# Filler matmuls to keep the PE array clocked up before the one-expert mixture and before the dispatched mixture, with the filler helper moved to module level

A Trainium2 kernel in raw Bass, reviewed for correctness before it was run.

## The reference

~~~python
import numpy as np
import jax
import jax.numpy as jnp
def _softmax(x, axis=-1):
    return jax.nn.softmax(x, axis=axis)
def _gelu(x):
    return jax.nn.gelu(x, approximate=True)
def _silu(x):
    return jax.nn.silu(x)
def _sigmoid(x):
    return jax.nn.sigmoid(x)
def _layernorm(x, axis=-1, eps=1e-05):
    m = jnp.mean(x, axis=axis, keepdims=True)
    v = jnp.var(x, axis=axis, keepdims=True)
    return (x - m) / jnp.sqrt(v + eps)
def _scatter_add(tgt, idx, src, axis=0):
    return tgt.at[idx].add(src)
def _segment_sum(src, seg, n):
    return jax.ops.segment_sum(src, seg, n)
kernel_name = 'mk_seq_postln_d2_jaxref_r8_584bde'
def setup_inputs(seed: int=0):
    np.random.seed(seed)
    _w = jnp.asarray
    def _L0_attn_setup():
        import jax, jax.numpy as jnp
        import numpy as np
        N_EMBD = 128
        N_HEAD = 16
        HEAD_DIM = N_EMBD // N_HEAD
        ROPE_THETA = 10000.0
        def _rope_cos_sin(seq_len, dim, dtype):
            inv_freq = 1.0 / ROPE_THETA ** (jnp.arange(0, dim, 2, dtype=jnp.float32) / dim)
            ang = jnp.arange(seq_len, dtype=jnp.float32)[:, None] * inv_freq[None, :]
            cos = jnp.concatenate([jnp.cos(ang), jnp.cos(ang)], axis=-1).astype(dtype)
            sin = jnp.concatenate([jnp.sin(ang), jnp.sin(ang)], axis=-1).astype(dtype)
            return (cos, sin)
        def _rotate_half(t):
            d = t.shape[-1] // 2
            return jnp.concatenate([-t[..., d:], t[..., :d]], axis=-1)
        key = jax.random.key(seed)
        k1, k2, k3 = jax.random.split(key, 3)
        B, S = (2, 256)
        x = jax.random.normal(k1, (B, S, N_EMBD), dtype=jnp.float32)
        w_qkv = jax.random.normal(k2, (N_EMBD, 3 * N_EMBD), dtype=jnp.float32) * (1.0 / np.sqrt(N_EMBD))
        w_out = jax.random.normal(k3, (N_EMBD, N_EMBD), dtype=jnp.float32) * (1.0 / np.sqrt(N_EMBD))
        return {'x': x, 'w_qkv': w_qkv, 'w_out': w_out}
    _L0_attn_in = _L0_attn_setup()
    def _L0_ffn_setup():
        import jax, jax.numpy as jnp
        import numpy as np
        B, S, H, E = (2, 1024, 128, 8)
        SCALE = 0.5
        key = jax.random.key(seed)
        k1, k2 = jax.random.split(key)
        x = jax.random.normal(k1, (B, S, H), dtype=jnp.float32)
        gate_w = jax.random.normal(k2, (E, H), dtype=jnp.float32) * 0.02
        coeff = SCALE * (1.0 + 0.05 * jnp.arange(E, dtype=jnp.float32))
        expert_w = coeff[:, None, None] * jnp.eye(H, dtype=jnp.float32)
        return {'x': x, 'gate_w': gate_w, 'expert_w': expert_w}
    _L0_ffn_in = _L0_ffn_setup()
    def _L1_attn_setup():
        import jax, jax.numpy as jnp
        import numpy as np
        D_MODEL = 128
        N_HEADS = 16
        WINDOW = 64
        GLOBAL_RATIO = 0.1
        HEAD_DIM = D_MODEL // N_HEADS
        NEG_INF = -1000000000.0
        B, L = (1, 256)
        key = jax.random.key(seed)
        ks = jax.random.split(key, 6)
        x = jax.random.normal(ks[0], (B, L, D_MODEL), jnp.float32)
        s = 1.0 / np.sqrt(D_MODEL)
        def lin(k):
            k1, k2 = jax.random.split(k)
            W = jax.random.uniform(k1, (D_MODEL, D_MODEL), jnp.float32, -s, s)
            b = jax.random.uniform(k2, (D_MODEL,), jnp.float32, -s, s)
            return (W, b)
        Wq, bq = lin(ks[1])
        Wk, bk = lin(ks[2])
        Wv, bv = lin(ks[3])
        Wo, bo = lin(ks[4])
        n_global = max(1, int(L * GLOBAL_RATIO))
        global_indices = jnp.sort(jax.random.randint(ks[5], (n_global,), 0, L))
        return dict(x=x, Wq=Wq, bq=bq, Wk=Wk, bk=bk, Wv=Wv, bv=bv, Wo=Wo, bo=bo, global_indices=global_indices)
    _L1_attn_in = _L1_attn_setup()
    def _L1_ffn_setup():
        import jax, jax.numpy as jnp
        import numpy as np
        NEG_INF = -1e+30
        def _moe_forward(x, router_w, router_b, w1, b1, w2, b2, top_k=2):
            B, S, D = x.shape
            E = router_w.shape[1]
            logits = jnp.einsum('bsd,de->bse', x, router_w) + router_b
            top_vals, top_idx = jax.lax.top_k(logits, top_k)
            keep = jax.nn.one_hot(top_idx, E, dtype=logits.dtype).sum(-2) > 0
            sparse_logits = jnp.where(keep, logits, NEG_INF)
            gating = jax.nn.softmax(sparse_logits, axis=-1)
            xf = x.reshape(-1, D)
            gf = gating.reshape(-1, E)
            h = jax.nn.relu(jnp.einsum('td,edh->eth', xf, w1) + b1[:, None, :])
            y = jnp.einsum('eth,ehd->etd', h, w2) + b2[:, None, :]
            out = jnp.einsum('etd,te->td', y, gf)
            return out.reshape(B, S, D)
        key = jax.random.key(seed)
        ks = jax.random.split(key, 5)
        B, S, D, E, H = (2, 256, 128, 8, 512)
        scale = 0.02
        return {'x': jax.random.normal(ks[0], (B, S, D), dtype=jnp.float32), 'router_w': jax.random.normal(ks[1], (D, E), dtype=jnp.float32) * scale, 'router_b': jnp.zeros((E,), dtype=jnp.float32), 'w1': jax.random.normal(ks[2], (E, D, H), dtype=jnp.float32) * scale, 'b1': jnp.zeros((E, H), dtype=jnp.float32), 'w2': jax.random.normal(ks[3], (E, H, D), dtype=jnp.float32) * scale, 'b2': jnp.zeros((E, D), dtype=jnp.float32)}
    _L1_ffn_in = _L1_ffn_setup()
    _d = {'L0_attn_x': _L0_attn_in['x'], 'L0_attn_w_qkv': _L0_attn_in['w_qkv'], 'L0_attn_w_out': _L0_attn_in['w_out'], 'L0_ffn_gate_w': _L0_ffn_in['gate_w'], 'L0_ffn_expert_w': _L0_ffn_in['expert_w'], 'L1_attn_Wq': _L1_attn_in['Wq'], 'L1_attn_bq': _L1_attn_in['bq'], 'L1_attn_Wk': _L1_attn_in['Wk'], 'L1_attn_bk': _L1_attn_in['bk'], 'L1_attn_Wv': _L1_attn_in['Wv'], 'L1_attn_bv': _L1_attn_in['bv'], 'L1_attn_Wo': _L1_attn_in['Wo'], 'L1_attn_bo': _L1_attn_in['bo'], 'L1_attn_global_indices': _L1_attn_in['global_indices'], 'L1_ffn_router_w': _L1_ffn_in['router_w'], 'L1_ffn_router_b': _L1_ffn_in['router_b'], 'L1_ffn_w1': _L1_ffn_in['w1'], 'L1_ffn_b1': _L1_ffn_in['b1'], 'L1_ffn_w2': _L1_ffn_in['w2'], 'L1_ffn_b2': _L1_ffn_in['b2']}
    _x0 = _d['L0_attn_x']
    _d['L0_attn_x'] = jax.random.normal(jax.random.fold_in(jax.random.key(seed), 1), (16, 256, 128), dtype=_x0.dtype)
    del _x0
    return _d
def reference(L0_attn_x, L0_attn_w_qkv, L0_attn_w_out, L0_ffn_gate_w, L0_ffn_expert_w, L1_attn_Wq, L1_attn_bq, L1_attn_Wk, L1_attn_bk, L1_attn_Wv, L1_attn_bv, L1_attn_Wo, L1_attn_bo, L1_attn_global_indices, L1_ffn_router_w, L1_ffn_router_b, L1_ffn_w1, L1_ffn_b1, L1_ffn_w2, L1_ffn_b2):
    def _L0_attn_ref(x, w_qkv, w_out):
        import jax, jax.numpy as jnp
        import numpy as np
        N_EMBD = 128
        N_HEAD = 16
        HEAD_DIM = N_EMBD // N_HEAD
        ROPE_THETA = 10000.0
        def _rope_cos_sin(seq_len, dim, dtype):
            inv_freq = 1.0 / ROPE_THETA ** (jnp.arange(0, dim, 2, dtype=jnp.float32) / dim)
            ang = jnp.arange(seq_len, dtype=jnp.float32)[:, None] * inv_freq[None, :]
            cos = jnp.concatenate([jnp.cos(ang), jnp.cos(ang)], axis=-1).astype(dtype)
            sin = jnp.concatenate([jnp.sin(ang), jnp.sin(ang)], axis=-1).astype(dtype)
            return (cos, sin)
        def _rotate_half(t):
            d = t.shape[-1] // 2
            return jnp.concatenate([-t[..., d:], t[..., :d]], axis=-1)
        B, S, E = x.shape
        H, D = (N_HEAD, HEAD_DIM)
        qkv = x @ w_qkv
        q, k, v = jnp.split(qkv, 3, axis=-1)
        q = q.reshape(B, S, H, D).transpose(0, 2, 1, 3)
        k = k.reshape(B, S, H, D).transpose(0, 2, 1, 3)
        v = v.reshape(B, S, H, D).transpose(0, 2, 1, 3)
        cos, sin = _rope_cos_sin(S, D, x.dtype)
        q = q * cos + _rotate_half(q) * sin
        k = k * cos + _rotate_half(k) * sin
        scale = 1.0 / np.sqrt(D)
        scores = jnp.einsum('bhqd,bhkd->bhqk', q, k) * scale
        causal = jnp.tril(jnp.ones((S, S), dtype=bool))
        scores = jnp.where(causal[None, None], scores, jnp.float32(-jnp.inf).astype(scores.dtype))
        attn = jax.nn.softmax(scores, axis=-1)
        out = jnp.einsum('bhqk,bhkd->bhqd', attn, v)
        out = out.transpose(0, 2, 1, 3).reshape(B, S, E)
        return out @ w_out
    def _L0_ffn_ref(x, gate_w, expert_w):
        import jax, jax.numpy as jnp
        import numpy as np
        B, S, H, E = (2, 1024, 128, 8)
        SCALE = 0.5
        scores = jnp.einsum('bsh,eh->bse', x, gate_w)
        chosen = jnp.argmax(scores, axis=-1)
        onehot = jax.nn.one_hot(chosen, gate_w.shape[0], dtype=x.dtype)
        expert_out = jnp.einsum('bsh,efh->bsef', x, expert_w)
        return x + jnp.einsum('bsef,bse->bsf', expert_out, onehot)
    def _L1_attn_ref(x, Wq, bq, Wk, bk, Wv, bv, Wo, bo, global_indices):
        import jax, jax.numpy as jnp
        import numpy as np
        D_MODEL = 128
        N_HEADS = 16
        WINDOW = 64
        GLOBAL_RATIO = 0.1
        HEAD_DIM = D_MODEL // N_HEADS
        NEG_INF = -1000000000.0
        B, L = (1, 256)
        Bb, Ll, Dm = x.shape
        H, Dh = (N_HEADS, HEAD_DIM)
        scale = 1.0 / jnp.sqrt(jnp.float32(Dh))
        Q = (x @ Wq.T + bq).reshape(Bb, Ll, H, Dh)
        K = (x @ Wk.T + bk).reshape(Bb, Ll, H, Dh)
        V = (x @ Wv.T + bv).reshape(Bb, Ll, H, Dh)
        half = WINDOW // 2
        W = WINDOW + 1
        pos = jnp.arange(Ll)[:, None] + jnp.arange(-half, half + 1)[None, :]
        valid = (pos >= 0) & (pos < Ll)
        posc = jnp.clip(pos, 0, Ll - 1)
        Kw = K[:, posc]
        Vw = V[:, posc]
        s_loc = jnp.einsum('blhd,blwhd->bhlw', Q, Kw) * scale
        s_loc = jnp.where(valid[None, None], s_loc, NEG_INF)
        a_loc = jax.nn.softmax(s_loc, axis=-1)
        local = jnp.einsum('bhlw,blwhd->blhd', a_loc, Vw)
        Kg = K[:, global_indices]
        Vg = V[:, global_indices]
        s_g = jnp.einsum('blhd,bghd->bhlg', Q, Kg) * scale
        a_g = jax.nn.softmax(s_g, axis=-1)
        glob = jnp.einsum('bhlg,bghd->blhd', a_g, Vg)
        out = 0.7 * local + 0.3 * glob
        return out.reshape(Bb, Ll, Dm) @ Wo.T + bo
    def _L1_ffn_ref(x, router_w, router_b, w1, b1, w2, b2):
        import jax, jax.numpy as jnp
        import numpy as np
        NEG_INF = -1e+30
        def _moe_forward(x, router_w, router_b, w1, b1, w2, b2, top_k=2):
            B, S, D = x.shape
            E = router_w.shape[1]
            logits = jnp.einsum('bsd,de->bse', x, router_w) + router_b
            top_vals, top_idx = jax.lax.top_k(logits, top_k)
            keep = jax.nn.one_hot(top_idx, E, dtype=logits.dtype).sum(-2) > 0
            sparse_logits = jnp.where(keep, logits, NEG_INF)
            gating = jax.nn.softmax(sparse_logits, axis=-1)
            xf = x.reshape(-1, D)
            gf = gating.reshape(-1, E)
            h = jax.nn.relu(jnp.einsum('td,edh->eth', xf, w1) + b1[:, None, :])
            y = jnp.einsum('eth,ehd->etd', h, w2) + b2[:, None, :]
            out = jnp.einsum('etd,te->td', y, gf)
            return out.reshape(B, S, D)
        return _moe_forward(x, router_w, router_b, w1, b1, w2, b2, top_k=2)
    x = L0_attn_x
    x = _layernorm(x + _L0_attn_ref(x, L0_attn_w_qkv, L0_attn_w_out), axis=-1)
    x = _layernorm(x + _L0_ffn_ref(x, L0_ffn_gate_w, L0_ffn_expert_w), axis=-1)
    x = _layernorm(x + _L1_attn_ref(x, L1_attn_Wq, L1_attn_bq, L1_attn_Wk, L1_attn_bk, L1_attn_Wv, L1_attn_bv, L1_attn_Wo, L1_attn_bo, L1_attn_global_indices), axis=-1)
    x = _layernorm(x + _L1_ffn_ref(x, L1_ffn_router_w, L1_ffn_router_b, L1_ffn_w1, L1_ffn_b1, L1_ffn_w2, L1_ffn_b2), axis=-1)
    return x
_drawn_inputs = setup_inputs
def setup_inputs(seed=0):
    import zlib
    import numpy as np
    out = dict(_drawn_inputs(seed))
    spreads = {'L1_ffn_router_b': (0.0, 0.1), 'L1_ffn_b1': (0.0, 0.355), 'L1_ffn_b2': (0.0, 0.1)}
    factors = {'L0_ffn_gate_w': 8.0,
     'L1_attn_Wq': 3.03,
     'L1_attn_bq': 8.0,
     'L1_attn_Wk': 3.084,
     'L1_attn_bk': 8.0}
    for name, (base, spread) in spreads.items():
        noise = np.random.default_rng([zlib.crc32(name.encode()), seed]).standard_normal(out[name].shape)
        drawn = base * np.exp(spread * noise) if base else spread * noise
        out[name] = jnp.asarray(drawn.astype(out[name].dtype))
    for name, factor in factors.items():
        out[name] = (out[name] * factor).astype(out[name].dtype)
    return out
~~~

## The kernel before

This version passed the check below.

Parts that the change does not touch are left out, as marked.

~~~python
from contextlib import ExitStack
import numpy as np
import concourse.bass as bass
from concourse import mybir
F32 = mybir.dt.float32
F32R = mybir.dt.float32r
I32 = mybir.dt.int32
ALU = mybir.AluOpType
ACT = mybir.ActivationFunctionType
AX = mybir.AxisListType
P = 128
D = 128
S = 256
B = 16
NT = B * S // P
DH = 8
SCALE = float(DH) ** -0.5
EPS = 1e-5
HALF = 32
WIN = P + HALF
NG = 25
NGE = 26
WG = NGE + WIN
KW = 2 * NGE + S
BIG = -1e30
W_LOCAL, W_GLOBAL = 0.7, 0.3
E = 8
TOKENS = B * S
BLOCK = 512
BLOCKS = 2 * TOKENS // BLOCK + E - 1
XW = D + 2
C_GOAL, C_WEIGHT = D, D + 1
REGION = TOKENS + BLOCK
SPARE = BLOCKS - 2 * TOKENS // BLOCK
XR_ROWS = E * REGION + SPARE * BLOCK
class Attention:
    def __init__(self, name, local, sem, passed, earlier=None):
# ... lines 38 to 68 left out
        if local:
# ... lines 70 to 75 left out
            self.route, self.e2_done, self.id_done = s("route"), s("e2_done"), s("id_done")
            self.sent = [s("sent0"), s("sent1")]
            self.steps = 22
class There:
# ... lines 80 to 82 left out
        self.scores = inner or 0 <= i < B
        self.late = inner or 1 <= i <= B
        self.finish = inner or 2 <= i <= B + 1
        self.pass2 = [self.late if j < 3 else self.scores for j in range(4)]
        self.inner = inner
        self.first = not inner and i == -1
        self.pair = inner or 4 <= i <= B + 3
    def max_step(self, j):
        return self.late if j == 0 else self.scores
def iterations(eng, local, body):
    if local:
        for i in range(-1, B + 4):
            body(i, i % 2, There(i, False))
        return
    for i in (-1, 0, 1):
        body(i, i % 2, There(i, False))
    with eng.Fori(2, B - 3, 2) as i:
        body(i, 0, There(i, True))
        body(i + 1, 1, There(i, True))
    for i in range(B - 2, B + 2):
        body(i, i % 2, There(i, False))
def ring_of(i):
    return i // 2 % 2
def sent_before(i):
    return 128 * ((i // 2 - 2) // 2)
def wait(eng, sem, value):
    if not isinstance(value, int) or value > 0:
        eng.wait_ge(sem, value)
def wait_apart(eng, passed, sem, value):
    if not isinstance(value, int) or value > 0:
        eng.wait_ge(sem, value).then_inc(passed, 1)
def local_items(u):
    return range(3 * u, min(3 * u + 3, 8))
ROUNDS = (("pj0", "og", "mx0", "ont", "mx1", "y", "q1", "xt", "mx3"),
          ("rp", "ot", "pj1", "rt", "q0", "vg", "rl", "mx2", "k0", "k1", "kg"))
MX_BANK = (0, 0, 1, 0)
def attention_pe(pe, L, T, W):
    def turn(out, in_):
        return pe.transpose(out, in_, T.ident[:])
    def turn_exact(out, in_):
        return pe.transpose(out.bitcast(F32R), in_, T.identr[:])
    def in_iteration(name, i, p, th):
        if name in ("og", "vg", "kg", "rt", "rl", "rp") and not L.local:
            return False
        if name in ("rt", "rl", "rp"):
            return th.pair and p == (name == "rp")
        if name in ("ot", "og", "ont", "y"):
            return th.finish
        if name[:2] == "mx":
            return th.max_step(int(name[2]))
        return th.scores if name == "vg" else th.turn_x if name == "xt" else th.prep
    def bank_read(name, i, p, th):
        bank = ROUNDS[name in ROUNDS[1]]
        before = [(x, i, p, th) for x in bank[:bank.index(name)]]
        if th.inner:
            before = [(x, i - 1, 1 - p, th) for x in bank] + before
        else:
            before = [(x, k, k % 2, There(k, False)) for k in range(-1, i) for x in bank] + before
        before = [x for x in before if in_iteration(*x)]
        if not before:
            return
        last, k, _, _ = before[-1]
        if last in ("rt", "rl", "rp"):
            signal, value = {"rt": (L.rt_kept, k - 2), "rl": (L.route, L.steps // 2 * (k - 4) + 1),
                             "rp": (L.route, L.steps // 2 * (k - 5) + 16)}[last]
            wait(pe, signal, value)
            return
        signal, value = {
            "ot": (L.on_done, k - 1), "og": (L.on_done, k - 1), "ont": (L.ot_kept, k - 1), "y": (L.r_done, k - 1),
            "mx0": (L.mx_kept, 4 * k), "mx1": (L.mx_kept, 4 * k + 1), "mx2": (L.mx_kept, 4 * k + 2),
            "mx3": (L.mx_kept, 4 * k + 3), "pj0": (L.pj_kept, 2 * k + 3), "pj1": (L.pj_kept, 2 * k + 4),
            "q0": (L.q_kept, 2 * k + 3), "q1": (L.q_kept, 2 * k + 4), "k0": (L.k_kept, 2 * k + 3),
            "k1": (L.k_kept, 2 * k + 4), "xt": (L.xt_kept, k + 3),
            "vg": (L.vg_kept if L.local else None, k + 1), "kg": (L.kg_kept if L.local else None, k + 2)}[last]
        wait(pe, signal, value)
    def body(i, p, th):
# ... lines 159 to 189 left out
        def round_pj(tau):
            bank_read(f"pj{tau}", i, p, th)
            pe.wait_ge(L.xt_kept, i + 2)
            m = pe.matmul(T.mi[tau][:, 0:3 * D], T.xt[:, tau * P:(tau + 1) * P], W.qkv[:], start=True, stop=True)
            m.then_inc(L.pj_done, 1)
        def round_ont():
# ... lines 196 to 200 left out
        def round_y():
            bank_read("y", i, p, th)
            pe.wait_ge(L.ot_kept, fin + 1)
            for tau in range(2):
                m = pe.matmul(T.mi[0][:, tau * P:(tau + 1) * P], T.ot[:, tau * P:(tau + 1) * P], W.out[:],
                              start=tau == 0, stop=True, skip_group_check=True)
            m.then_inc(L.y_done, 1)
        def round_mx(j):
# ... lines 209 to 215 left out
        def round_stack(keys, tau):
            name = f"{'qk'[keys]}{tau}"
            bank_read(name, i, p, th)
            pe.wait_ge(L.ts_done, 2 * (i + 1) + tau + 1)
            bank = T.mi[name in ROUNDS[1]]
            for t in range(4):
                m = turn_exact(bank[:, t * P:(t + 1) * P],
                               T.tsr[:, tau, (4 * keys + t) * P:(4 * keys + t + 1) * P])
            m.then_inc(L.sk_done, 1)
        def round_kg():
            bank_read("kg", i, p, th)
            pe.wait_ge(L.ts_done, 2 * (i + 1) + 2)
            for t in range(4):
                for kt in range(2):
                    m = pe.matmul(T.mi[1][:, t * 32:t * 32 + NGE], T.tsr[:, kt, (4 + t) * P:(5 + t) * P],
                                  T.pick[:, kt, :], start=t == 0 and kt == 0, stop=kt == 1, skip_group_check=True)
            m.then_inc(L.kg_done, 1)
        def round_rt():
            bank_read("rt", i, p, th)
            pe.wait_ge(L.xs_in, 16 * (i - 2))
            for a in range(4):
                m = turn(T.mi[1][:, a * P:(a + 1) * P], T.xs[ring_of(i)][:, 0, a, 0:D])
            m.then_inc(L.rt_done, 2)
        def round_rl():
            bank_read("rl", i, p, th)
            pe.wait_ge(L.rt_kept, i - 2)
            for a in range(4):
                m = pe.matmul(T.mi[1][:, a * E:(a + 1) * E], T.xrt[:, a * P:(a + 1) * P], W.router[:],
                              start=a == 0, stop=True, skip_group_check=True)
            m.then_inc(L.rl_done, 2)
        def round_rp():
            bank_read("rp", i, p, th)
            pe.wait_ge(L.route, L.steps // 2 * (i - 5) + 14)
            m = pe.matmul(T.mi[1][:, 0:4 * E], T.tri[:], T.both[:, :, :].rearrange("p a e -> p (a e)"),
                          start=True, stop=True, skip_group_check=True)
            for a in range(4):
                m = pe.matmul(T.mi[1][:, (a + 1) * E:5 * E], T.ones[:],
                              T.both[:, a:a + 1, :].to_broadcast([P, 4 - a, E]),
                              start=False, stop=True, skip_group_check=True)
            m.then_inc(L.rp_done, 2)
        def keep_array_busy():
            wait(pe, L.red_done, L.units * (4 * i + 3) + 3)
            for _ in range(4):
                pe.matmul(T.s1[0][:, 0:P], T.ident[:], T.ident[:], start=True, stop=True)
        def pass1(j, u):
            unit = L.units * (4 * i + j) + u
            bank = T.s1[u % L.ring1]
            if u == 0 and j == 0:
                pe.wait_ge(L.k_kept, 2 * i + 2)
                if L.local:
                    pe.wait_ge(L.kg_kept, i + 1)
            if u == 0:
                pe.wait_ge(L.q_in[j], L.q_base + 16 * i + 16)
            wait(pe, L.red_done, unit - L.ring1 + 1)
            q, k = T.qs[p][j], T.ks[p]
            if L.local:
                for c in range(2):
                    tau, t = divmod(2 * u + c, 4)
                    lo = tau * (KW - WG)
                    m = pe.matmul(bank[:, c * WG:(c + 1) * WG], q[:, t, tau * P:(tau + 1) * P],
                                  k[:, t, lo:lo + WG], start=c == 0, stop=True, skip_group_check=True)
            elif u == 0:
                for t in range(4):
                    m = pe.matmul(bank[:, t * P:(t + 1) * P], q[:, t, 0:P], k[:, t, NGE:NGE + P],
                                  start=t == 0, stop=True, skip_group_check=True)
            else:
                for c in range(2):
                    t = 2 * (u - 1) + c
                    m = pe.matmul(bank[:, c * S:(c + 1) * S], q[:, t, P:S], k[:, t, NGE:NGE + S],
                                  start=c == 0, stop=True, skip_group_check=True)
            m.then_inc(L.p1_done, 1)
        def pass2(j, u):
            js = (j + 1) % 4
            par, batch = (n, i - 1) if j < 3 else (p, i)
            unit = L.units * (4 * i + j - 3) + u
            bank = T.s2[u % 2 if L.local else (j + u) % 2]
            if u == 0:
                pe.wait_ge(L.mrow[js], L.q_base + 16 * batch + 16)
            wait_apart(pe, L.passed, L.exp_done, unit - L.ring2 + 1)
            q, k = T.qs[par][js], T.ks[par]
            if L.local and u == 3:
                for t in range(4):
                    m = pe.matmul(bank[32 * t:32 * t + 32, 0:S], T.kg[par][:, t, :], q[:, t, :].bitcast(F32),
                                  start=True, stop=True)
            elif L.local:
                for c, item in enumerate(local_items(u)):
                    kt, t = divmod(item, 4)
                    lo = kt * (S - WIN)
                    m = pe.matmul(bank[:, c * WIN:(c + 1) * WIN], k[:, t, NGE + kt * P:NGE + (kt + 1) * P],
                                  q[:, t, lo:lo + WIN], start=c == 0, stop=True, skip_group_check=True)
            elif u == 0:
                for t in range(4):
                    m = pe.matmul(bank[:, t * P:(t + 1) * P], k[:, t, NGE + P:NGE + S], q[:, t, P:S],
                                  start=t == 0, stop=True, skip_group_check=True)
            else:
                for c in range(2):
                    t = 2 * (u - 1) + c
                    m = pe.matmul(bank[:, c * S:(c + 1) * S], k[:, t, NGE:NGE + P], q[:, t, :],
                                  start=c == 0, stop=True, skip_group_check=True)
            m.then_inc(L.p2_done, 1)
        def pv(j, part):
# ... lines 317 to 322 left out
            if part == 2:
# ... lines 324 to 326 left out
                m = pe.matmul(T.og[:, r * S:(r + 1) * S], T.vgb[n][:, j, :], pb[:, 3, 0:S],
                              start=j == 0, stop=False, skip_group_check=True)
            elif L.local:
                pe.wait_ge(L.masked, 4 * step + 3 + part)
                flat = pb[:, :, :].rearrange("p u c -> p (u c)")
                for t in range(4):
                    item = 4 * part + t
                    lo = r * S + part * (S - WIN)
                    m = pe.matmul(T.ov[32 * t:32 * t + 32, lo:lo + WIN], T.vb[n][:, part, j, t, :],
                                  flat[:, item * WIN:(item + 1) * WIN],
                                  start=j == 0 and part == 0, stop=False, skip_group_check=True)
            else:
                pe.wait_ge(L.masked, 3 * step + 3)
                for t in range(4):
                    if part == 0:
                        m = pe.matmul(T.ov[32 * t:32 * t + 32, r * S:(r + 1) * S], T.vb[n][:, 0, j, t, :],
                                      pb[:, 1 + t // 2, t % 2 * S:(t % 2 + 1) * S],
                                      start=j == 0, stop=False, skip_group_check=True)
                    else:
                        m = pe.matmul(T.ov[32 * t:32 * t + 32, r * S + P:(r + 1) * S], T.vb[n][:, 1, j, t, :],
                                      pb[:, 0, t * P:(t + 1) * P],
                                      start=False, stop=False, skip_group_check=True)
            if part == L.kept:
                m.then_inc(L.pv_done, 1)
# ... lines 351 to 354 left out
                if th.scores:
                    pass1(j, u)
                if j == 0 and u == 0 and in_iteration("rp", i, p, th):
                    round_rp()
                if j in (0, 1) and u == 0 and th.prep:
                    round_pj(j)
                if j == 0 and u == 1 and th.finish:
                    round_ot()
                if j == 0 and u == 2 and th.finish and L.local:
                    round_og()
                if j == 1 and u == (1 if L.local else 0) and th.finish:
                    round_ont()
                if j == 1 and u == 2 and in_iteration("rt", i, p, th):
                    round_rt()
                if j == 2 and u == 1 and L.local and th.scores:
                    round_vg()
                if j == 2 and u == 2 and in_iteration("rl", i, p, th):
                    round_rl()
                if j == 2 and u == 0 and th.finish:
                    round_y()
                if j == 3 and u in (0, 2) and th.prep:
                    round_stack(1, u // 2)
                if j == 3 and u == 0 and th.turn_x:
                    round_xt(i + 2, p)
                if u == L.units - 1 and th.max_step(j) and not (L.local and j == 0):
                    round_mx(j)
                if th.pass2[j]:
                    pass2(j, u)
                if th.late and u > 0:
                    pv(j, u - 1)
            if j in (1, 2) and th.prep:
                round_stack(0, j - 1)
            if L.local and j == 0 and th.max_step(j):
                round_mx(j)
        if L.local and th.prep:
            round_kg()
            keep_array_busy()
    iterations(pe, L.local, body)
def attention_act(act, L, T, W):
    def body(i, p, th):
        n = 1 - p
        fin = i - 2
        def keep_pv():
            act.wait_ge(L.pv_done, 4 * fin + 4)
            if not (isinstance(i, int) and i == 2):
                act.wait_ge(L.ot_done, L.kept * fin)
            act.copy(T.ovs[:, :, :], T.ov[:, :].rearrange("p (r q) -> p r q", r=2)).then_inc(L.ov_kept, 1)
            if L.local:
                act.copy(T.ogs[:, :, :], T.og[:, :].rearrange("p (r q) -> p r q", r=2)).then_inc(L.ov_kept, 1)
        def keep_xt(batch):
            act.wait_ge(L.xt_done, batch + 1)
            wait(act, L.pj_done, 2 * batch)
            act.copy(T.xt[:, :], T.mi[0][:, 0:S]).then_inc(L.xt_kept, 1)
        def keep_mx(j):
            js = (j + 3) % 4
            batch = i - 1 if j == 0 else i
            act.wait_ge(L.mx_done, 4 * i + j)
            wait(act, L.mrow[js], L.q_base + 16 * batch)
            rows = 4 * L.parts
            act.copy(T.mt[js][0:rows, :], T.mi[MX_BANK[j]][0:rows, 0:S]).then_inc(L.mx_kept, 1)
        def split_hi(tau):
            act.wait_ge(L.sum_done, 2 * (i + 1) + tau + 1)
            wait(act, L.sk_done, 4 * (i + 1))
            if L.local:
                wait(act, L.kg_done, i + 1)
            ts = T.tsr[:, tau, :].rearrange("p (h c d) -> p h c d", h=32, d=DH)
            rq = T.rq[:, tau, :].rearrange("p (h o d) -> p h o d", h=32, o=1)
            act.copy(ts[:, 0:16, 0:3:2, :], rq[:, 0:16].to_broadcast([P, 16, 2, DH]))
            act.copy(ts[:, 16:32, 0:2, :], rq[:, 16:32].to_broadcast([P, 16, 2, DH])).then_inc(L.hi_done, 1)
        def keep_ot():
            act.wait_ge(L.ont_done, fin + 1)
            wait(act, L.y_done, fin)
            act.copy(T.ot[:, :], T.mi[0][:, 0:S]).then_inc(L.ot_kept, 1)
# ... lines 428 to 436 left out
        def exp(j, u):
            step = 4 * i + j - 3
            pb = T.p[(j + 1) % 2]
            bank = T.s2[u % 2 if L.local else (j + u) % 2]
            cols = (S if u == 3 else len(local_items(u)) * WIN) if L.local else 512
            act.wait_ge(L.p2_done, L.units * step + u + 1)
            if u == 0:
                wait(act, L.pv_done, step - 1)
            lo = 3 * WIN * u if L.local and u < 3 else 512 * u
            act.activation(pb[:, :, :].rearrange("p u c -> p (u c)")[:, lo:lo + cols], bank[:, 0:cols], ACT.Exp,
                           scale=SCALE).then_inc(L.exp_done, 1)
        def keep_rt():
# ... lines 449 to 481 left out
def attention_dve(dve, L, T, W, x_all_in=None):
    def body(i, p, th):
# ... lines 484 to 551 left out
        def maxima(j, u):
            step = 4 * i + j
            bank = T.s1[u % L.ring1]
            if u == 0:
                wait(dve, L.msp_done, step - 1)
# ... lines 557 to 560 left out
            if L.local:
                for c in range(2):
                    item = 2 * u + c
                    lo = c * WG + (0 if item // 4 else NGE)
                    masked_maximum(item, bank[:, lo:lo + WIN], T.band[:, item // 4, :])
                lo = 0 if u < 2 else WIN
                m = dve.tensor_reduce(T.nm[:, j % 2, 1, 2 * u:2 * u + 2],
                                      bank[:, 0:2 * WG].rearrange("p (h k) -> p h k", k=WG)[:, :, lo:lo + NG],
                                      AX.X, ALU.max, negate=True)
            elif u == 0:
                for t in range(4):
                    m = masked_maximum(t, bank[:, t * P:(t + 1) * P], T.causal[:, P:S])
            else:
                for c in range(2):
                    m = masked_maximum(2 + 2 * u + c, bank[:, c * S:(c + 1) * S], T.causal[:, :])
            m.then_inc(L.red_done, 1)
        def residual():
# ... lines 578 to 631 left out
        def positions():
            dve.wait_ge(L.rp_done, i - 3)
            count = T.count[:, :].rearrange("p (o e) -> p o e", o=1)
            dve.tensor_tensor(T.pos[:, :, :], T.mi[1][:, 0:4 * E].rearrange("p (a e) -> p a e", e=E),
                              count.to_broadcast([P, 4, E]), ALU.add).then_inc(L.route, 1)
            dve.wait_ge(L.route, at + 15)
            dve.tensor_tensor(T.count[:, :], T.count[:, :], T.mi[1][:, 4 * E:5 * E], ALU.add).then_inc(L.route, 1)
        def places():
            dve.wait_ge(L.route, at + 15)
# ... lines 641 to 646 left out
            dve.wait_ge(L.route, at + 18)
            wait(dve, L.sent[ring_of(i)], sent_before(i))
            dve.tensor_copy(T.placei[ring_of(i)][:, :], T.place[:, :]).then_inc(L.route, 1)
        def weights_of_choices():
# ... lines 651 to 696 left out
def attention_pool(pool, L, T, W):
    def body(i, p, th):
# ... lines 699 to 775 left out
        def token_numbers():
            q = ring_of(i)
            wait(pool, L.sent[q], sent_before(i))
            pool.tensor_copy(T.xs[q][:, :, :, C_GOAL].bitcast(I32), T.tok[:, :, 2 * (i - 4):2 * (i - 2)]).then_inc(L.id_done, 1)
        def send(pair, first, last):
            q = ring_of(pair)
            for c in range(first, last):
# ... lines 783 to 786 left out
                pool.indirect_dma_start(
                    T.xr[:, :], bass.IndirectOffsetOnAxis(ap=T.placei[q][:, c:c + 1], axis=0), T.xs[q][:, c // 4, c % 4, :],
                    None).then_inc(L.sent[q], 16)
        def send_some(j):
            if p == 0 and i > 5:
# ... lines 792 to 823 left out
def attention_sp(sp, L, T, W, behind_first=None):
    def body(i, p, th):
# ... lines 826 to 835 left out
        def gather_pair():
            sp.wait_ge(L.x_out, 2 * (i - 2))
            wait(sp, L.sent[ring_of(i)], sent_before(i))
            for choice in range(2):
                sp.dma_start(T.xs[ring_of(i)][:, choice, :, 0:D],
# ... lines 841 to 859 left out
HID = 512
HC = HID // P
G4 = 4
GT = G4 * P
GROUPS = NT // G4
# ... lines 865 to 949 left out
def spread_gates(pe, M, T, g, p, e):
# ... lines 951 to 953 left out
    pe.matmul(T.gb[e % 2][:, :], T.sel[:, e * P:(e + 1) * P], T.gt[p][:, :],
              start=True, stop=True).then_inc(M.g_done, 1)
def keep_gates(act, M, T, g, p):
    act.wait_ge(M.gt_done, g + 1)
# ... lines 958 to 1074 left out
def one_expert_dve(dve, M, T, x_from):
# ... lines 1076 to 1080 left out
    def body(g, p):
        for e in range(E):
            dve.wait_ge(M.g_done, E * g + e + 1)
            wait(dve, M.y_done, E * g + e - 3)
            dve.tensor_tensor(T.xm[e % 4], T.xt4[p][:, :], T.gb[e % 2][:, :], ALU.mult).then_inc(M.xm_done, 1)
            if e == 3 and has_next(g):
                route(g + 1)
# ... lines 1088 to 1110 left out
WRING, XRING, YRING = 4, 6, 3
PLAN = 14
STEPS = BLOCKS * HC
BY_VECTOR = (0, 2, 4, 6)
# ... lines 1115 to 1134 left out
def plan_blocks(dve, M, Z, L):
# ... lines 1136 to 1141 left out
    dve.wait_ge(L.route, L.steps * B // 2)
    dve.tensor_copy(Z.table[:, 2 * BLOCKS:2 * BLOCKS + E], Z.count[:, :]).then_inc(M.plan, 1)
    dve.tensor_tensor(Z.used[:, :], Z.count[:, :], Z.region[:, :], ALU.subtract).then_inc(M.plan, 1)
    dve.wait_ge(M.plan, 2)
    dve.tensor_tensor(grid(Z.cmp[:, :]), column(Z.used[:, :], E), grid(Z.steps[:, :]), ALU.is_gt).then_inc(M.plan, 1)
# ... lines 1147 to 1177 left out
def all_scattered(eng, M):
    for r in range(YRING):
        eng.wait_ge(M.scattered[r], 64 * len(range(r, BLOCKS, YRING)))
def dispatched_sp(sp, M, Z, sent, out):
    def weights(b):
        r = b % WRING
# ... lines 1184 to 1202 left out
    for q in range(2):
        sp.wait_ge(sent[q], 16 * NT)
    tokens(0)
    for b in range(1, BLOCKS):
# ... lines 1207 to 1215 left out
def dispatched_pe(pe, M, Z):
# ... lines 1217 to 1229 left out
    def hidden(n):
# ... lines 1231 to 1236 left out
        else:
            wait(pe, M.hi_even, n // 2 - 1)
        three(Z.hb[n % 4][:, :], piece(b, 0, 0, c), piece(b, 0, 1, c), Z.xh[b % 2], Z.xl[b % 2],
              True, True).then_inc(M.h_done, 1)
    def out(n):
        b, c = divmod(n, HC)
# ... lines 1243 to 1247 left out
    def back(b):
        pe.wait_ge(M.yt_kept, b + 1)
        wait(pe, M.ys_done, 2 * b)
        for a in range(G4):
            m = pe.transpose(Z.mi[1][:, a * P:(a + 1) * P], Z.yt[b % 2][:, a * P:(a + 1) * P], Z.ident[:])
        m.then_inc(M.back_done, 1)
    turn(0)
# ... lines 1255 to 1267 left out
def dispatched_act(act, M, Z):
# ... lines 1269 to 1272 left out
    def relu(n):
# ... lines 1274 to 1276 left out
        wait(act, M.lo_done, n - 1)
        act.activation(Z.relu[n % 2], Z.hb[n % 4][:, :], ACT.Relu, bias=bias).then_inc(M.relu_done, 1)
        if n % 2 == 0:
            wait(act, M.o_done, n - 3)
            act.activation(Z.hh[n % 4], Z.hb[n % 4][:, :], ACT.Relu, bias=bias).then_inc(M.hi_even, 1)
    def keep_outputs(b):
        act.wait_ge(M.o_done, HC * (b + 1))
# ... lines 1284 to 1385 left out
def constants():
# ... lines 1387 to 1397 left out
    return {
        "ident": np.eye(P),
        "causal": np.concatenate([np.zeros((P, P)), causal], axis=1),
        "band": np.stack(band, axis=1),
# ... lines 1402 to 1408 left out
        "first": np.tile(np.arange(8, 0, -1), (P, 4)),
# ... lines 1410 to 1412 left out
        "steps": np.tile(np.arange(E) * BLOCK, E)[None, :],
# ... lines 1414 to 1418 left out
def build(nc, a):
    with ExitStack() as ctx:
        def sb(name, shape, dt=F32):
            return ctx.enter_context(nc.sbuf_tensor(name, shape, dt))
        def sem(name):
            return ctx.enter_context(nc.semaphore(name))
        bank = [ctx.enter_context(nc.psum_tensor(f"bank{i}", [P, 512], F32)) for i in range(8)]
        passed = sem("passed")
        T = Tensors()
        T.ident, T.identr = sb("ident", [P, P]), sb("identr", [P, P], F32R)
        T.causal, T.band, T.rows = sb("causal", [P, S]), sb("band", [P, 2, WIN]), sb("rows", [P, 1])
        T.cos, T.sin = sb("cos", [P, 2, DH]), sb("sin", [P, 2, DH])
# ... lines 1431 to 1452 left out
        kidx, gi, gif = sb("kidx", [P, 2]), sb("gi", [P, NG], mybir.dt.int32), sb("gif", [P, NG])
        x_a, x_b = sb("x_a", [P, NT, D]), sb("x_b", [P, NT, D])
        T.xf = [sb("xf", [P, G4, D]).ap(), T.xin.ap().rearrange("p a b d -> p (a b) d")]
        T.xt4 = [sb(f"xt4_{i}", [P, GT]) for i in range(2)]
# ... lines 1457 to 1467 left out
        T.sel = sb("sel", [P, E * P], F32R)
        T.yb, T.gb = bank[4:6], bank[6:8]
        T.xs = [sb(f"xs{q}", [P, 2, 4, XW]) for q in range(2)]
        T.xrt, T.tri, T.ones = sb("xrt", [P, 4 * P]), sb("tri", [P, P]), sb("ones", [P, P])
        T.tok, T.count, T.region = sb("tok", [P, 2, NT], I32), sb("count", [P, E]), sb("region", [P, E])
        T.xr = nc.dram_tensor("xr", (XR_ROWS, XW), F32).ap()
        def flat(t, width):
# ... lines 1475 to 1485 left out
        V0.parts_dram = nc.dram_tensor("parts", (2 * E, P, 2 * GT), F32).ap()
        Z = Tensors()
        Z.ident, Z.mhalf, Z.tok = T.ident, T.mhalf, T.tok
        Z.mi, Z.hb, Z.yb = [bank[0], bank[1]], [bank[2], bank[3], bank[6], bank[7]], [bank[4], bank[5]]
        Z.xb = [sb(f"rows{r}", [P, 4, XW])[:, :, :] for r in range(XRING)]
        Z.hh, Z.hl = flat(T.tsr, GT), flat(T.ks[0], GT)[0:2] + flat(T.ks[1], GT)[0:2]
# ... lines 1492 to 1500 left out
        Z.ve, Z.rstd, Z.shift = ([sb(f"z_{n}{g}", [P, G4]) for g in range(GROUPS)] for n in ("ve", "rstd", "shift"))
        Z.count, Z.region, Z.steps, Z.upto = T.count, T.region, sb("steps", [P, E * E]), sb("upto", [P, E * E])
        Z.block, Z.used, Z.blocks_of, Z.ends = (
            sb("block", [P, BLOCKS * E]), sb("used", [P, E]), sb("blocks_of", [P, E]), sb("ends", [P, E]))
# ... lines 1505 to 1509 left out
        Z.y_dram = nc.dram_tensor("y_rows", (2 * TOKENS + (E + SPARE) * BLOCK, D), F32).ap()
        T.mi, T.s1, T.ov = [bank[0], bank[1]], [bank[2], bank[3], bank[7]], bank[4]
        L0, L1 = Attention("l0", False, sem, passed), None
        L1 = Attention("l1", True, sem, passed, L0)
        T.s2, T.og = [bank[5], bank[6]], bank[7]
        x_dram = a["x"]
        W0, W1 = Tensors(), Tensors()
# ... lines 1517 to 1525 left out
        sel = x_b.ap().rearrange("p a d -> p (a d)")[0:E, 0:E * P]
        first_sp = [(T.ident, "ident"), (W0.qkv, "w0_qkv")]
        first_act = [(T.cos, "cos"), (T.sin, "sin"), (T.causal, "causal"), (W0.out, "w0_out"), (kidx, "kidx")]
        n_first = 16 * (len(first_sp) + len(first_act) + 2)
        loads = [(V0.gate, "gate"), (V0.expert, "expert"), (T.first, "first"), (T.band, "band"), (T.rows, "rows"),
                 (T.diag, "diag"), (W1.router, "router"), (T.tri, "tri"), (T.tok, "tok"), (W1.qkv, "w1_qkv"),
                 (W1.out, "w1_out")]
        rows = [(W1.bqkv, "b1_qkv"), (W1.bo, "bo"), (W1.rb, "rb"), (T.count, "region"),
                (T.region, "region"), (Z.steps, "steps"), (Z.upto, "upto"), (Z.block, "block")]
        n_const = 16 * (len(loads) + len(rows) + len(T.vgb))
        W1.x_batch = lambda b: x_a[:, bass.ds(2 * b, 2), :]
        W1.resid, W1.x_next = x_a, x_b
        left = [(L1.pv_done, 4 * B), (L1.p2_done, 4 * 4 * B), (L1.ot_done, 2 * B), (L1.y_done, B)]
        block = ctx.enter_context(nc.Block())
        @block.sync
        def _(sp):
            def other_constants():
                sp.dma_start(x_a[:, :, :], x_dram.rearrange("b (a p) d -> p (b a) d", p=P)).then_inc(x_a_in, 16)
                for t, name in loads:
                    sp.dma_start(t.ap(), a[name]).then_inc(const_in, 16)
                for t, name in rows:
                    sp.dma_start(t.ap(), a[name].to_broadcast([P, a[name].shape[1]])).then_inc(const_in, 16)
                sp.wait_ge(once, 1)
                sp.wait_ge(zeroed, 5)
            for t, name in first_sp:
                sp.dma_start(t.ap(), a[name]).then_inc(first_in, 16)
            attention_sp(sp, L0, T, W0, other_constants)
            for g in T.vgb:
                sp.dma_start(g.ap(), a["ninth"].rearrange("p (j c) -> p j c", j=4)).then_inc(const_in, 16)
            sp.wait_ge(L0.x_out, NT)
            mixture_sp(sp, F0, T, x_b, V0)
            sp.wait_ge(F0.x_out, NT)
            attention_sp(sp, L1, T, W1)
            sp.wait_ge(L1.x_out, NT)
            for signal, value in left:
                sp.wait_ge(signal, value)
            for r in range(4):
                sp.wait_ge(F0.w_out[r], 8 * GROUPS)
            sp.wait_ge(F0.spare_in, 16)
            out = a["out"].rearrange("b (a p) d -> p (b a) d", p=P)
            dispatched_sp(sp, F1, Z, L1.sent, out)
        @block.tensor
        def _(pe):
            pe.wait_ge(first_in, n_first)
            pe.wait_ge(once, 5)
            attention_pe(pe, L0, T, W0)
            pe.wait_ge(L0.exp_done, 3 * 4 * B)
            pe.wait_ge(L0.r_done, B)
            pe.wait_ge(L0.red_done, 3 * 4 * B)
            pe.wait_ge(const_in, n_const)
            pe.wait_ge(once, 11)
            one_expert_pe(pe, F0, T, V0)
            pe.wait_ge(zeroed, 13)
            pe.wait_ge(F0.r_done, GROUPS)
            pe.wait_ge(F0.gt_kept, GROUPS)
            attention_pe(pe, L1, T, W1)
            pe.wait_ge(L1.exp_done, 4 * 4 * B)
            pe.wait_ge(L1.r_done, B)
            pe.wait_ge(L1.red_done, 4 * 4 * B)
            dispatched_pe(pe, F1, Z)
        @block.scalar
        def _(act):
            for t, name in first_act:
                act.dma_start(t.ap(), a[name]).then_inc(first_in, 16)
            act.dma_start(gi.ap(), a["gi"].to_broadcast([P, NG])).then_inc(first_in, 16)
            act.dma_start(sel, a["sel"]).then_inc(first_in, 16)
            act.wait_ge(zeroed, 1)
            act.activation(warm[:, :], T.mhalf[:, :], ACT.Exp)
            act.wait_ge(zeroed, 3)
            attention_act(act, L0, T, W0)
            act.wait_ge(L0.pv_done, 4 * B)
            act.wait_ge(zeroed, 11)
            one_expert_act(act, F0, T, V0, x_a)
            act.wait_ge(F0.back_done, GROUPS)
            attention_act(act, L1, T, W1)
            for signal, value in left:
                act.wait_ge(signal, value)
            dispatched_act(act, F1, Z)
        @block.vector
        def _(dve):
            for j in range(4):
                m = dve.memset(T.qs[1][j][:, :, :].bitcast(F32), 0.0)
            m.then_inc(once, 1)
            dve.memset(T.sel[:, :].bitcast(F32), 0.0).then_inc(once, 1)
            dve.memset(T.pick[:, :, :].bitcast(F32), 0.0).then_inc(once, 1)
            dve.memset(T.pick4[:, :, :, :], 0.0).then_inc(once, 1)
            dve.wait_ge(first_in, n_first)
            dve.tensor_copy(T.identr[:], T.ident[:]).then_inc(once, 1)
            dve.tensor_copy(gif[:], gi[:]).then_inc(once, 1)
            dve.wait_ge(once, 6)
            for kt in range(2):
                dve.tensor_scalar(T.pick[:, kt, 0:NG], gif[:], kidx[:, kt:kt + 1], None,
                                  ALU.is_equal).then_inc(once, 1)
            for kt in range(2):
                dve.tensor_scalar(T.pick4[:, kt, :, 0:NG], gif[:].rearrange("p (o g) -> p o g", o=1).to_broadcast([P, 4, NG]),
                                  kidx[:, kt:kt + 1], None, ALU.is_equal).then_inc(once, 1)
# ... lines 1622 to 1627 left out
            one_expert_dve(dve, F0, T, x_b)
            attention_dve(dve, L1, T, W1)
            plan_blocks(dve, F1, Z, L1)
            for signal, value in left:
                dve.wait_ge(signal, value)
            dispatched_dve(dve, F1, Z)
        @block.gpsimd
        def _(pool):
# ... lines 1636 to 1664 left out
            pool.wait_ge(const_in, n_const)
            pool.wait_ge(F0.x_out, NT)
            attention_pool(pool, L1, T, W1)
            for signal, value in left:
                pool.wait_ge(signal, value)
# ... lines 1670 to 1672 left out
def kernel(L0_attn_x, L0_attn_w_qkv, L0_attn_w_out, L0_ffn_gate_w, L0_ffn_expert_w, L1_attn_Wq, L1_attn_bq,
# ... lines 1674 to 1680 left out
    arrays.update(
# ... lines 1682 to 1687 left out
        gi=np.asarray(L1_attn_global_indices)[None, :],
        tok=(np.arange(2)[None, :, None] * TOKENS + np.arange(NT)[None, None, :] * P
             + np.arange(P)[:, None, None]).astype(np.int32),
        router=L1_ffn_router_w, rb=np.asarray(L1_ffn_router_b)[None, :],
# ... lines 1692 to 1697 left out
    a = {k: nc.dram_tensor(f"in_{k}", v.shape, mybir.dt.from_np(v.dtype), kind="ExternalInput").ap()
         for k, v in arrays.items()}
    a["out"] = nc.dram_tensor("result", (B, S, D), F32, kind="ExternalOutput").ap()
# ... lines 1701 to 1704 left out
~~~

## The change

The PE array falls to half clock when it idles, and it idles at two phase boundaries: between the first attention and the one-expert mixture, and between the second attention and the dispatched mixture. The change makes `keep_array_busy` a shared helper that multiplies the identity by itself into a scratch PSUM bank. It issues 12 such products before `one_expert_pe` and 14 before `dispatched_pe`. The second batch is timed to start when all but the last few row scatters of the second attention have completed, so that the array is warm when the first token rows arrive.

~~~diff
--- before.py
+++ after.py
@@ -115,8 +115,11 @@
     return range(3 * u, min(3 * u + 3, 8))
 ROUNDS = (("pj0", "og", "mx0", "ont", "mx1", "y", "q1", "xt", "mx3"),
           ("rp", "ot", "pj1", "rt", "q0", "vg", "rl", "mx2", "k0", "k1", "kg"))
 MX_BANK = (0, 0, 1, 0)
+def keep_array_busy(pe, bank, ident, count):
+    for _ in range(count):
+        pe.matmul(bank[:, 0:P], ident[:], ident[:], start=True, stop=True)
 def attention_pe(pe, L, T, W):
     def turn(out, in_):
         return pe.transpose(out, in_, T.ident[:])
     def turn_exact(out, in_):
@@ -252,12 +255,11 @@
                 m = pe.matmul(T.mi[1][:, (a + 1) * E:5 * E], T.ones[:],
                               T.both[:, a:a + 1, :].to_broadcast([P, 4 - a, E]),
                               start=False, stop=True, skip_group_check=True)
             m.then_inc(L.rp_done, 2)
-        def keep_array_busy():
+        def fill_picking():
             wait(pe, L.red_done, L.units * (4 * i + 3) + 3)
-            for _ in range(4):
-                pe.matmul(T.s1[0][:, 0:P], T.ident[:], T.ident[:], start=True, stop=True)
+            keep_array_busy(pe, T.s1[0], T.ident, 4)
         def pass1(j, u):
             unit = L.units * (4 * i + j) + u
             bank = T.s1[u % L.ring1]
             if u == 0 and j == 0:
@@ -387,9 +389,9 @@
             if L.local and j == 0 and th.max_step(j):
                 round_mx(j)
         if L.local and th.prep:
             round_kg()
-            keep_array_busy()
+            fill_picking()
     iterations(pe, L.local, body)
 def attention_act(act, L, T, W):
     def body(i, p, th):
         n = 1 - p
@@ -1573,16 +1575,19 @@
             pe.wait_ge(L0.r_done, B)
             pe.wait_ge(L0.red_done, 3 * 4 * B)
             pe.wait_ge(const_in, n_const)
             pe.wait_ge(once, 11)
+            keep_array_busy(pe, T.gb[0], T.ident, 12)
             one_expert_pe(pe, F0, T, V0)
             pe.wait_ge(zeroed, 13)
             pe.wait_ge(F0.r_done, GROUPS)
             pe.wait_ge(F0.gt_kept, GROUPS)
             attention_pe(pe, L1, T, W1)
             pe.wait_ge(L1.exp_done, 4 * 4 * B)
             pe.wait_ge(L1.r_done, B)
             pe.wait_ge(L1.red_done, 4 * 4 * B)
+            pe.wait_ge(L1.sent[1], 16 * NT - 32)
+            keep_array_busy(pe, Z.hb[2], T.ident, 14)
             dispatched_pe(pe, F1, Z)
         @block.scalar
         def _(act):
             for t, name in first_act:
~~~

## The check

The check is the build for the chip, then a run in the instruction-level simulator with its race detector on. The run must end, and the outputs must be finite and agree with the reference within bounds. The ways it can end:

A. it passes
B. a data race: two accesses to the same memory (SBUF, PSUM or DRAM) that nothing orders, a PSUM bank conflict among them
C. a semaphore race: a wait that different increments can meet, or an increment or clear that is not ordered with a wait and can change what the wait sees
D. deadlock or hang: instructions wait on each other for ever, whether the build finds the cycle, the simulator stops, or the run times out
E. NaN or inf turns up in an output or on the way
F. wrong values: finite, but they differ from the reference by more than the check allows
G. a read of memory that was never written or still holds another tile's data, or an access out of bounds
H. the build refuses the kernel: no space, an operand or instruction that the hardware rules do not allow, or a check of the builder such as low-precision accumulation
I. the chip stops the program with an error

## The review, before the run

**The new semaphore wait.** This is the line that deserves the least trust: `pe.wait_ge(L1.sent[1], 16 * NT - 32)`. NT is 32, so the value is 480.

The pool engine adds 16 per `indirect_dma_start` through `.then_inc(L.sent[q], 16)`. Pairs run at i = 4, 6, …, 18, and `ring_of` sends 6, 10, 14 and 18 to ring 1. Four pairs of eight scatters give 512, which is the value SP waits for with `sp.wait_ge(sent[q], 16 * NT)`.

Every other visible wait on this semaphore uses `sent_before(i)`, a multiple of 128. Such a value means that all earlier scatters on the ring have landed, and the next pair's scatters come only after it. Only one set of increments can meet such a wait.

The value 480 is different. It is 384 + 96, six scatters' worth out of the last pair's eight. No visible line orders those eight among themselves; four lines inside `send` are not shown. If they are in flight together, 480 can be met by any six of them, or by partial counts from all eight. The Trainium skill's DMA page says that DMAs sharing a semaphore can fill each other's counts, and asks for one semaphore per in-flight slot.

Nothing reads data on the strength of this wait, since the filler touches only the identity and a scratch bank. The values therefore cannot go wrong. A detector that asks which increments a wait stands for would still refuse it. The kernel's other DMA waits (`first_in`, `const_in`, `scattered[r]`, `mrow[js]`, `q_in[j]`) use whole groups or one transfer per semaphore step. The wait is harmless to the detector only if it treats scatters from one pool queue as completing in order, or if the omitted lines serialise them.

**Deadlock on that wait.** The last scatters need the route steps, whose last PE input is `round_rp` at i = 19. That is issued inside `attention_pe`, before the wait. None of the shown dependencies makes a scatter wait for `dispatched_pe`. The total of 512 exceeds 480, so the wait ends.

**First filler bank.** `T.gb[0]` is bank 6, which was `T.s2[1]` in the first attention. Its reader there is ACT's `exp`. The PE has already passed `pe.wait_ge(L0.exp_done, 3 * 4 * B)`, which is 192: three units, four steps, sixteen batches. DVE reads `gb[0]` only after `g_done`, which comes from a later PE matmul. Safe.

**Second filler bank.** `Z.hb[2]` is bank 6 again. `pe.wait_ge(L1.exp_done, 4 * 4 * B)` is 256 and covers all its `exp` reads. The dispatched ACT code waits for `h_done` before it reads any `hb`; that increment follows the filler in PE order. No bank conflict is visible.

**Accumulation state.** Each filler has `start=True, stop=True`, so no group stays open. `spread_gates` starts its own group, and `hidden` calls `three` with True flags, which overwrites the filler. Neither phase accumulates onto the 128 filler columns. The PE-on-PE writes to one bank here are in program order, as in the earlier filler on `T.s1[0]`.

**Operands.** `T.ident` is loaded under `first_in`, which the PE waits for at the start. `Z.ident = T.ident` keeps it live to the end. The shapes are 128×128 fp32, as in the filler that already passed.

**Refactor.** `fill_picking` keeps the old wait on `L.red_done` and the old bank and count of 4. Its call site keeps the same condition. `L1.sent` exists because L1 is built with local True. No name is left dangling.

**Numerics.** Identity products are finite and no result reads them.

Chances: A 0.31, B 0.03, C 0.60, D 0.02, E 0.005, F 0.01, G 0.01, H 0.01, I 0.005.

Forecast: C

## The result

The version failed with a semaphore race.

~~~text
SemaphoreRace: PE (I-7879) waits for semaphore $250 l1_sent1 >= 480, which can be met by Pool (I-17999) (incremented it to 400), Pool (I-18002) (incremented it to 416), Pool (I-18005) (incremented it to 432), Pool (I-18008) (incremented it to 448), Pool (I-18011) (incremented it to 464), Pool (I-18014) (incremented it to 480) and also by Pool (I-18005) (incremented it to 432), Pool (I-18008) (incremented it to 448), Pool (I-18011) (incremented it to 464), Pool (I-18014) (incremented it to 480), Pool (I-18017) (incremented it to 496), Pool (I-18020) (incremented it to 512): on hardware the wait may pass after either.
~~~

## The repair

A later version passed the same check. Against the failing version:

~~~diff
--- before.py
+++ after.py
@@ -1579,19 +1579,19 @@
             keep_array_busy(pe, T.gb[0], T.ident, 12)
             one_expert_pe(pe, F0, T, V0)
             pe.wait_ge(zeroed, 13)
             pe.wait_ge(F0.r_done, GROUPS)
             pe.wait_ge(F0.gt_kept, GROUPS)
             attention_pe(pe, L1, T, W1)
             pe.wait_ge(L1.exp_done, 4 * 4 * B)
             pe.wait_ge(L1.r_done, B)
             pe.wait_ge(L1.red_done, 4 * 4 * B)
-            pe.wait_ge(L1.sent[1], 16 * NT - 32)
+            pe.wait_ge(F1.pads_in, 16 * E)
             keep_array_busy(pe, Z.hb[2], T.ident, 14)
             dispatched_pe(pe, F1, Z)
         @block.scalar
         def _(act):
             for t, name in first_act:
                 act.dma_start(t.ap(), a[name]).then_inc(first_in, 16)
             act.dma_start(gi.ap(), a["gi"].to_broadcast([P, NG])).then_inc(first_in, 16)
             act.dma_start(sel, a["sel"]).then_inc(first_in, 16)
             act.wait_ge(zeroed, 1)
~~~

## Why

**The fault.** The failing line is `pe.wait_ge(L1.sent[1], 16 * NT - 32)`. With NT = 32 the value is 480, which is neither the semaphore's final total nor a boundary between two pairs of iterations.

**Who increments it.** Each `indirect_dma_start` in `send` adds 16 to `L.sent[q]`. `ring_of(i)` is `i // 2 % 2`, so among the pairs i = 4, 6, …, 18 ring 1 takes i = 6, 10, 14 and 18. The total that SP waits for is `16 * NT` = 512, which is 32 scatters, or eight for each of the four pairs.

**Why 384 is settled.** For i = 18, `sent_before(i)` is 128 * ((9 - 2) // 2) = 384. The waits in `token_numbers`, `gather_pair` and the place calculation hold the last pair back until the count has reached 384. The earlier 24 scatters have therefore all landed before the last pair's eight begin. The message agrees, because the first increment it lists is the one to 400.

**Why 480 is ambiguous.** From 384 the wait needs 96 more, which is six scatters out of eight. The message names two such sets. One is the six Pool instructions I-17999 to I-18014, with counts 400 to 480. The other is the six from I-18005 to I-18020, with counts 432 to 512.

The first set leaves out the last two scatters and the second leaves out the first two. The checker therefore does not take program order on the Pool queue as completion order, and more than one set of six among the eight can satisfy the wait. The Trainium skill's page "DMA: Bandwidth & Descriptors" supports this: nothing orders DMAs across the 16 engines, and DMAs in flight on one semaphore can fill each other's counts.

**The repair.** It replaces that one line with `pe.wait_ge(F1.pads_in, 16 * E)`, a value of 128 on another semaphore, and the check then passes. The PE no longer waits on a partial count of the `sent[1]` scatters in flight, and the check reports no competing sets of increments for the new wait.

This removes the ambiguous wait and does not hide it. No ordering that the data needs is lost, because the version before the change had no wait on `sent[1]` in the PE at this point and passed. The price is that the filler now starts at a different event.

**What has nothing to do with it.** The module-level `keep_array_busy`, the renamed `fill_picking`, the 12 products into `T.gb[0]` and the 14 into `Z.hb[2]` all stand unchanged in the passing version.

**Alternatives, not run.** `16 * NT`, the full total, should be unambiguous but would start the filler only after the last scatter on the ring. `16 * NT - 128`, which is 384, should also be unambiguous because the last pair waits for that value.

**What is not settled.** The definition of `F1.pads_in` and its increments are left out, so it is inferred that 128 is its full total. Whether the new event keeps the array warm as well as the old one is not run.

## On a chip

Little harm is to be expected on a chip: the wait could pass after different scatters, as the tool says, but it affects when the filler and the PE work behind it start, not what they compute. The filler reads `T.ident` and writes a bank already released by `exp_done`, and `dispatched_pe` passed without this wait in the version before the change, so no result rests on it. This is drawn from the code and that earlier run; no chip run is shown.

## The review in hindsight

The review was right, and the deciding step was the count. It wrote that "480 is different. It is 384 + 96, six scatters' worth out of the last pair's eight", and then that it "can be met by any six of them". The two sets in the message are exactly such sixes, and the list starts at 400, just above the 384 that the review found to be settled.

It compared 480 with the `sent_before` values and the full total, and saw that such a multiple of 128 names one set of increments while 480 need not. It also kept apart whether data could go wrong and whether the checker would object, so the harmless use of the filler did not talk it out of the finding.

The remaining doubt was whether scatters from one Pool queue count as completing in order, or whether the omitted lines serialise them. The run answers that: the checker does not assume the first here, and the message shows the last eight not serialised. No real flaw shows in the steps that led to the forecast.

## What to carry to other kernels

When a change adds a wait on a semaphore shared by several DMAs, check whether the value is a point where every earlier DMA must have landed and no later one can have started. A value inside a group in flight, such as the total minus two transfers, can be met by several subsets, even when all come from one queue in program order. The check rejected such a wait here even though no result rested on it, so look for a group boundary that the next group itself waits for, the full total or another event with a single meaning.
